# A change to a kernel

A Trainium2 kernel in raw Bass. Each change is traced through the code before it is run; then its result is given, and at the end why.

## The inputs

The reference program's inputs, by name, type and shape:

~~~text
x: float32 [6250, 256]
src: int32 [100000]
dst: int32 [100000]
L0_gnn_W: float32 [4, 64, 256]
L0_gnn_att: float32 [4, 128]
L0_mix_Wqkv: float32 [256, 768]
L0_mix_Wout: float32 [256, 256]
L0_mix_gamma: float32 [256]
L0_ffn_W_gat: float32 [256, 16]
L0_ffn_att_src: float32 [4, 4]
L0_ffn_att_dst: float32 [4, 4]
L0_ffn_b_gat: float32 [16]
L0_ffn_ln_gamma: float32 [16]
L0_ffn_ln_beta: float32 [16]
L0_ffn_W1: float32 [4, 256, 512]
L0_ffn_b1: float32 [4, 512]
L0_ffn_W2: float32 [4, 512, 256]
L0_ffn_b2: float32 [4, 256]
L0_ffn_edge_index: int32 [2, 131072]
~~~

## The kernel

This version passes the check below. Parts that the changes do not touch are left out, as marked.

~~~python
from contextlib import ExitStack
import concourse.bass as bass
from concourse import mybir
P = 128
N = 6250
NT = (N + P - 1) // P
NPAD = NT * P
LAST = N - (NT - 1) * P
D = 256
H = 4
EPS = 1e-5
NEG = -1.0e30
NOWHERE = 1 << 20
NS = NT + 1
MIX_HEADS, MIX_DIM = 8, 32
# ... lines 16 to 18 left out
V_ROW = 2 * (P + 1)
KV_EARLY = 39
# ... lines 21 to 37 left out
GNN = Graph("gnn", 100000, 784, 14, 256, 0.01, 28, 4, 4)
FFN = Graph("ffn", 131072, 1024, 16, 16, 0.2, 32, 2, 1)
# ... lines 40 to 63 left out
class Kernel:
# ... lines 65 to 69 left out
    def sb(self, stack, name, shape, dt=F32):
        return stack.enter_context(self.nc.sbuf_tensor(f"{self.part}_{name}", list(shape), dt))
    def several(self, stack, name, *shapes):
        sizes = [1] * len(shapes)
        for n, shape in enumerate(shapes):
            for d in shape[1:]:
                sizes[n] *= d
        whole, at, views = self.sb(stack, name, [P, sum(sizes)]), 0, []
        for shape, size in zip(shapes, sizes):
            view = whole[0:shape[0], at:at + size]
            if len(shape) == 3:
                view = view.rearrange("p (a b) -> p a b", b=shape[2])
            elif len(shape) == 4:
                view = view.rearrange("p (a b c) -> p a b c", b=shape[2], c=shape[3])
            views.append(view)
            at += size
        return views
    def ps(self, stack, name, shape, dt=F32):
        return stack.enter_context(self.nc.psum_tensor(f"{self.part}_{name}", list(shape), dt))
    def sem(self, stack, name):
        sem = self.nc.alloc_semaphore(f"{self.part}_{name}")
        if stack not in self.sems:
            self.sems[stack] = []
            stack.callback(self.clear_sems, stack)
        self.sems[stack].append(sem)
        return sem
# ... lines 96 to 98 left out
    def dram(self, name, shape, dt=F32):
        t = self.nc.dram_tensor(name, list(shape), dt, kind="Internal").ap()
        self.scratch[name] = t
        return t
    def setup(self):
# ... lines 104 to 109 left out
        self.tile_at = self.sb(keep, "tile_at", [P, NS])
        self.node_at = self.sb(keep, "node_at", [P, NS])
        self.ones_half = self.sb(keep, "ones_half", [P, 1], BF16)
        self.start_rows = {g.name: self.sb(keep, f"start_rows_{g.name}", [P, NT + 1, 1 + H]) for g in (GNN, FFN)}
        self.ed = {name: rows[:, 0:NT, 1:1 + H] for name, rows in self.start_rows.items()}
        self.seg_at = {g.name: self.sb(keep, f"seg_at_{g.name}", [P, NT + 1], I32) for g in (GNN, FFN)}
        self.end_at = {g.name: self.sb(keep, f"end_at_{g.name}", [P, NT], I32) for g in (GNN, FFN)}
        self.mend_at = {g.name: self.sb(keep, f"mend_at_{g.name}", [P, 1], I32) for g in (GNN, FFN)}
        self.whole_neg = {g.name: self.sb(keep, f"whole_neg_{g.name}", [P, 1]) for g in (GNN, FFN)}
        self.row_first = {g.name: self.sb(keep, f"row_first_{g.name}", [P, 1]) for g in (GNN, FFN)}
# ... lines 120 to 126 stand in the diff
        self.seg_dram = {g.name: self.dram(f"seg_{g.name}", [P * g.width, 1 + H]) for g in (GNN, FFN)}
        self.state_dram = {g.name: self.dram(f"state_{g.name}", [P * g.width + 1, g.state]) for g in (GNN, FFN)}
        ident, ones, lane, tile_at, node_at = self.ident, self.ones, self.lane, self.tile_at, self.node_at
        with ExitStack() as here:
            lane_i = self.sb(here, "lane_i", [P, P], I32)
            tile_i, node_i = self.sb(here, "tile_i", [P, NS], I32), self.sb(here, "node_i", [P, NS], I32)
            counted = self.sem(here, "counted")
            block = here.enter_context(nc.Block())
            @block.gpsimd
            def _(pool):
                pool.iota(lane_i[:, :], pattern=[[1, P]], base=0, channel_multiplier=0)
                pool.iota(tile_i[:, :], pattern=[[P, NS]], base=0, channel_multiplier=0)
                pool.iota(node_i[:, :], pattern=[[P, NS]], base=0, channel_multiplier=1).then_inc(counted, 1)
# ... lines 140 to 160 left out
    def search_few(self, g, stack):
        return self.sb(stack, f"few_{g.name}", [P, NS, g.width // g.sample])
    def search_parts(self, g, stack):
        S, B = g.width // g.sample, g.sample
# ... lines 165 to 170 left out
        (first_made, rows_counted, at_row_ready, samples_in, at_block_ready, blocks_in, base_ready, shifted,
         taken, places_ready) = (self.sem(stack, f"{name}_{n}") for n in names)
        class Steps:
            placed, next_taken = places_ready, taken
            def dve_first(dve, later):
                dve.tensor_scalar(bound[:, :], self.tile_at[:, :], -1.0, self.row_first[g.name][:, 0:1], ALU.mult, ALU.add)
                dve.drain()
                dve.tensor_tensor(later[:, :, :], self.lane[:, :].unsqueeze(1).to_broadcast([P, NS, P]),
                                  bound[:, :].unsqueeze(2).to_broadcast([P, NS, P]), ALU.is_gt).then_inc(first_made, 1)
            def pe_first(pe, later, out):
                pe.wait_ge(first_made, 1)
# ... lines 182 to 187 stand in the diff
                dve.drain()
                dve.tensor_copy(at_row[:, :], row[:, :]).then_inc(at_row_ready, 1)
            def pool_samples(pool, few):
                bound = pool.to_reg(P - 1)
                pool.wait_ge(at_row_ready, 1)
                for t in range(NS):
                    pool.indirect_dma_start(out=few[:, t, :], out_offset=None, in_=self.sample_dram[g.name][:, :],
                                            in_offset=bass.IndirectOffsetOnAxis(ap=at_row[:, t:t + 1], axis=0),
                                            bounds_check=bound, oob_is_err=False).then_inc(samples_in, 16)
            def dve_blocks(dve, few):
                dve.wait_ge(samples_in, 16 * NS)
# ... lines 199 to 214 left out
            def dve_base(dve, few):
                dve.wait_ge(blocks_in, 16 * NS)
# ... lines 217 to 221 left out
            def pe_next(pe, out):
                pe.wait_ge(base_ready, 1)
                pe.matmul(out[:, 0:NT], self.next_node[:, :], base[:, 0:NT], start=True, stop=False)
                pe.matmul(out[:, 0:NT], self.next_tile[:, :], base[:, 1:NS], start=False, stop=True).then_inc(shifted, 1)
            def dve_places(dve, following):
                dve.drain()
                dve.wait_ge(shifted, 1)
# ... lines 229 to 246 left out
    def kv_parts(self, stack):
        v_row = self.sb(stack, "v_row", [P, 2, V_ROW])
        names = ("v_ones", "kv_made", "kv_taken", "pad_set")
        v_ones, kv_made, kv_taken, pad_set = (self.sem(stack, n) for n in names)
        v_out = [self.sem(stack, f"v_out{s}") for s in range(2)]
        xt, wqkv, K = self.xt_all, self.wqkv, self.X
        def columns(s):
            return v_row[:, s, :].rearrange("p (j c) -> p j c", j=2)
        class Steps:
            def dve_ones(dve):
                for s in range(2):
                    ins = dve.memset(columns(s)[:, :, P:P + 1], 1.0)
                ins.then_inc(v_ones, 1)
            def dve_pad(dve):
# ... lines 261 to 266 stand in the diff
                if t >= 2:
                    pe.wait_ge(kv_taken, t - 1)
                for k in range(2):
                    mm = pe.matmul(out[:, t % 2, :], xt[:, t, k, :], wqkv[:, k, D:3 * D], start=(k == 0), stop=(k == 1))
                mm.then_inc(kv_made, 1)
            def act_kv(act, t, made):
# ... lines 273 to 276 left out
                if t >= 2:
                    act.wait_ge(v_out[t % 2], 16 * (t // 2))
# ... lines 279 to 281 left out
                act.activation(K[0:rows, t, :], made[0:rows, t % 2, 0:D], ACT.Copy).then_inc(kv_taken, 1)
            def sp_v(sp, t):
                sp.wait_ge(kv_taken, t + 1)
                sp.dma_start(self.v_dram[t * P:(t + 1) * P, :], v_row[:, t % 2, :]).then_inc(v_out[t % 2], 16)
            def sp_end(sp):
                for s in range(2):
                    sp.wait_ge(v_out[s], 16 * ((NT + 1 - s) // 2))
        return Steps
    def sort_parts(self, stack):
        io = self.io
        W, HALF = FFN.width, FFN.width // 2
# ... lines 293 to 298 left out
        few = self.sb(stack, "few_keys", [P, W // FFN.sample])
        tp = self.ps(stack, "sort_tp", [P, 2, HALF])
        placed, loaded, ready, turned, back, sorted_ready, tables_out = \
            (self.sem(stack, f"sort_{n}") for n in ("placed", "loaded", "ready", "turned", "back", "sorted_ready", "tables_out"))
# ... lines 303 to 314 left out
        at, _ = turned_buffers()
        class Steps:
# ... lines 317 to 333 left out
            def dve_stages(dve):
# ... lines 335 to 386 left out
                for k in range(ROW_BITS + 1, top + 1):
# ... lines 388 to 396 left out
                    for bit in bits_here:
                        if bit == bits_here[0] or bit == 0:
                            for h in range(2):
                                if bit == bits_here[0]:
                                    dve.wait_ge(back, (n - 1) * 2 + h + 1)
                                ins = compare(now, half(h), 1 << bit)
                                if bit == 0:
                                    ins.then_inc(ready, 1)
# ... lines 405 to 439 left out
            def sp_tables(sp):
# ... lines 441 to 443 left out
                sp.dma_start(self.sample_dram["ffn"][:, :], few[:, :]).then_inc(tables_out, 16)
                sp.wait_ge(tables_out, 32)
        return Steps
    def project(self, kv, kv_done, parts):
        nc, io = self.nc, self.io
        ident = self.ident
        X, xt = self.X, self.xt_all
        full = GNN.edges // GNN.width
        LOADS = NT // 7
        with ExitStack() as here:
            dst_i, edges = self.sb(here, "dst_i", [P, GNN.width], I32), self.sb(here, "sorted_dst", [P, GNN.width])
            few = self.sb(here, "few_dst", [P, GNN.width // GNN.sample])
            later = self.sb(here, "later", [P, NS, P], BF16)
# ... lines 457 to 473 left out
            find, found_few = self.search_parts(GNN, here), self.search_few(GNN, here)
            tp, pz = self.ps(here, "tp", [P, 2, 512]), self.ps(here, "pz", [P, 2, 512])
            pkv = self.ps(here, "pkv", [P, 2, 512])
# ... lines 477 to 506 left out
            def _(sp):
# ... lines 508 to 512 left out
                def load_x(g):
                    a, tiles = g * 7, (7 if g < LOADS - 1 else 6)
# ... lines 515 to 591 left out
            def _(pe):
# ... lines 593 to 618 left out
                for what, n in plan():
# ... lines 620 to 623 left out
                    elif what == "kv":
                        if n == 0:
                            pe.wait_ge(find.next_taken, 1)
# ... lines 627 to 632 left out
            def _(act):
# ... lines 634 to 641 left out
                def copy_turned(t):
                    act.wait_ge(turned, t + 1)
                    act.activation(xt[:, t, :, :].rearrange("p k n -> p (k n)"), tp[:, t % 2, 0:D], ACT.Copy).then_inc(xt_ready, 1)
                def copy_z(t):
                    act.wait_ge(projected, t + 1)
# ... lines 647 to 652 left out
                for k in range(2):
                    act.activation(wz[:, k, 0:D], pz[:, k, 0:D], ACT.Copy)
                    ins = act.activation(wz[:, k, D:D + 2 * H], tp[:, k, 0:2 * H], ACT.Copy)
                ins.then_inc(w_ready, 1)
# ... lines 657 to 674 left out
            def _(dve):
# ... lines 676 to 691 left out
                dve.tensor_copy(few[:, :], edges[:, :].rearrange("p (s b) -> p s b", b=GNN.sample)[:, :, 0]).then_inc(dst_ready, 1)
# ... lines 693 to 723 left out
                for k in stages:
                    if k == ROW_BITS + 2 and next(stages) == k:
# ... lines 726 to 729 left out
                        for u in range(GNN.slots):
                            dve.tensor_copy(parts.idx[:, u, :], self.edge_src["gnn"][:, u * GNN.chunk:(u + 1) * GNN.chunk]) \
                               .then_inc(parts.idx_ready, 1)
# ... lines 733 to 743 left out
    def starts_parts(self, g, mine, pa, pb):
        W = g.width
# ... lines 746 to 748 left out
        (seg, same, last, chain, carry_in, lastt, ramp, row_at, until, joined, whole, diag, whole_row) = self.several(
            mine, "start_parts",
            [P, W, 1 + H],
            [P, W],
            [P, H],
            [H, P + 1],
# ... lines 755 to 766 left out
        seg_loaded, last_ready, spread, chained, turned, ramps, carry_taken = (self.sem(mine, n) for n in names)
        class Steps:
# ... lines 769 to 775 left out
            def sp_end(sp):
                sp.wait_ge(seg_loaded, 16)
            def dve_all(dve):
                dve.wait_ge(ramps, 1)
                dve.tensor_copy(ramp[:, :], ramp_i)
                dve.tensor_copy(row_at[:, :], row_i[:, :])
                dve.wait_ge(seg_loaded, 16)
                dve.tensor_scalar(neg[:, :], seg[:, :, 0], NEG, None, ALU.mult)
                dve.tensor_scalar(same[:, :], seg[:, :, 0], -1.0, 1.0, ALU.mult, ALU.add)
                dve.tensor_reduce(whole[:, :], seg[:, :, 0], AX, ALU.max)
                dve.drain()
                dve.tensor_scalar(whole[:, :], whole[:, :], -1.0, 1.0, ALU.mult, ALU.add)
                for h in range(H):
                    dve.tensor_tensor_scan(ed[:, h, :], same[:, :], seg[:, :, 1 + h], 0.0, ALU.mult, ALU.add)
                dve.drain()
                dve.tensor_copy(last[:, :], ed[:, :, W - 1])
                dve.tensor_scalar(whole_neg[:, :], whole[:, :], -NEG, NEG, ALU.mult, ALU.add)
                dve.tensor_scalar(diag[:, :], ident[:, :], whole[:, 0:1], None, ALU.mult)
                dve.drain()
                dve.sem_inc(last_ready, 1)
                dve.tensor_tensor(ramp[:, :], ramp[:, :], seg[:, :, 0], ALU.mult)
                dve.tensor_scalar(joined[:, :], seg[:, 0, 0:1], -1.0, 1.0, ALU.mult, ALU.add)
                dve.drain()
                dve.tensor_reduce(until[:, :], ramp[:, :], AX, ALU.min)
                dve.drain()
                dve.tensor_tensor(until[:, :], until[:, :], row_at[:, :], ALU.add)
                dve.drain()
                dve.tensor_scalar(until[:, :], until[:, :], -float(NOWHERE), None, ALU.add)
                dve.drain()
                dve.tensor_tensor(until[:, :], until[:, :], joined[:, :], ALU.mult)
                dve.drain()
                dve.tensor_scalar(self.mend_at[g.name][:, :], until[:, :], float(NOWHERE), None, ALU.add)
                dve.wait_ge(spread, 1)
                dve.tensor_copy(whole_row[:, :], pb[0:H, :])
                dve.tensor_copy(lastt[:, :], pa[0:H, :])
                dve.memset(chain[:, 0:1], 0.0)
                dve.drain()
                dve.tensor_tensor_scan(chain[:, 1:P + 1], whole_row[:, :], lastt[:, :], 0.0, ALU.mult, ALU.add).then_inc(chained, 1)
                dve.wait_ge(turned, 1)
                dve.tensor_copy(carry_in[:, :], pa[:, 0:H]).then_inc(carry_taken, 1)
                dve.drain()
                for h in range(H):
                    dve.tensor_tensor_scan(ed[:, h, :], same[:, :], seg[:, :, 1 + h], carry_in[:, h:h + 1], ALU.mult, ALU.add)
            def pe_last(pe):
                pe.wait_ge(last_ready, 1)
                pe.transpose(pa[0:H, :], last[:, :], ident[:, :])
                pe.matmul(pb[0:H, :], ones[:, 0:H], diag[:, :], start=True, stop=True).then_inc(spread, 1)
            def pe_chain(pe):
                pe.wait_ge(chained, 1)
                pe.transpose(pa[:, 0:H], chain[:, 0:P], ident[0:H, 0:H]).then_inc(turned, 1)
        return Steps
# ... lines 827 to 844 stand in the diff
                begun.pool_ramps(pool)
                find.pool_samples(pool, few)
# ... lines 847 to 870 stand in the diff
                mm.then_inc(k_turned, 1)
                pe.wait_ge(k_diag, 1)
# ... lines 873 to 878 stand in the diff
                    kv.act_kv(act, t, pkv)
                for g in range(groups):
                    act.wait_ge(shifted, g + 1)
                    part = K[:, g * 7:(g + 1) * 7, :]
                    act.activation(part, part, ACT.Exp).then_inc(k_exp, 1)
            @block.vector
# ... lines 885 to 892 stand in the diff
                    kv.dve_taken(dve, t)
                    dve.tensor_tensor(km[:, :], km[:, :], K[:, t, :], ALU.max)
                dve.drain()
                dve.sem_inc(km_ready, 1)
                dve.wait_ge(k_turned, 1)
                dve.tensor_reduce(kcol[:, :], tp[:, :, 0:P], AX, ALU.max)
                dve.drain()
                for k in range(2):
                    ins = dve.tensor_scalar(kdiag[:, k, :], ident[:, :], kcol[:, k:k + 1], None, ALU.mult)
                ins.then_inc(k_diag, 1)
                dve.wait_ge(k_spread, 1)
                dve.tensor_copy(kmax[:, :], spread[:, 0, 0:D])
                dve.drain()
# ... lines 906 to 912 stand in the diff
            idx = self.sb(stack, "idx", [P, g.slots, g.chunk], I32)
            idx_ready, gather_begun = self.sem(sems, "idx_ready"), self.sem(sems, "gather_begun")
            gathered = [self.sem(sems, f"gathered{s}") for s in range(g.slots)]
        return Parts
    def first_gathers(self, pool, parts, bound, c):
        pool.wait_ge(parts.idx_ready, c + 1)
        pool.sem_inc(parts.gather_begun, 1)
        for t in range(GNN.chunk):
            pool.indirect_dma_start(
                out=parts.got[:, c, t, :], out_offset=None, in_=self.row_dram["gnn"][:, :],
                in_offset=bass.IndirectOffsetOnAxis(ap=parts.idx[:, c, t:t + 1], axis=0),
                bounds_check=bound, oob_is_err=False).then_inc(parts.gathered[c], 16)
    def chunk_parts(self, g, stack, fin, finm, parts):
        W, T, C, R, S, K = g.width, g.chunk, g.cols, g.row, g.state, g.per_head
        Q, KQ, SLOTS = g.passes, g.per_head // g.passes, g.slots
# ... lines 928 to 930 left out
        (e, m, dl, pm) = self.several(
            stack, "chunk_parts",
            [P, H, T],
            [P, 2, H, T + 1],
            [P, H, T + 1],
            [P, H, T])
# ... lines 937 to 947 left out
        logits_ready, w_ready, r_ready, weighed, scanned, carried, m_taken, rows_ready = (self.sem(stack, n) for n in names)
        idx_ready, gather_begun, gathered = parts.idx_ready, parts.gather_begun, parts.gathered
        last_weighed = self.sem(stack, "last_weighed")
        stored = [self.sem(stack, f"stored{s}") for s in range(2)]
# ... lines 952 to 956 left out
        class Steps:
            def pool_gather(pool, bound, c, i, u):
                pool.wait_ge(idx_ready, c + 1)
                if not first(i):
                    pool.wait_ge(weighed, c - (SLOTS - 1))
                    if g is GNN:
                        pool.wait_ge(last_weighed, c - (SLOTS - 1))
# ... lines 964 to 998 left out
            def act_exps(act, c, u):
                s = u % 2
                act.wait_ge(logits_ready, c + 1)
                act.activation(w[:, :, :], pm[:, :, :], ACT.Exp).then_inc(w_ready, 1)
# ... lines 1003 to 1008 left out
                act.activation(idx[:, u, :], src[:, bass.ds((c + SLOTS) * T, T)], ACT.Copy).then_inc(idx_ready, 1)
            def dve_weigh(dve, c, u):
# ... lines 1011 to 1014 left out
                for h in range(H - 1 if g is GNN else H):
                    mine = got[:, u, :, h * K:(h + 1) * K]
                    ins = dve.tensor_tensor(of_head(h, s).rearrange("p q k t -> p t q k"), mine.rearrange("p t (q k) -> p t q k", q=Q),
                                            w[:, h, :].unsqueeze(2).unsqueeze(3).to_broadcast([P, T, Q, KQ]), ALU.mult)
                ins.then_inc(weighed, 1)
                dve.drain()
            def act_weigh(act, c, u):
                s, h = u % 2, H - 1
                act.wait_ge(r_ready, c + 1)
                for t in range(T):
                    ins = act.activation(of_head(h, s)[:, :, :, t], got[:, u, t, h * K:(h + 1) * K].rearrange("p (q k) -> p q k", q=Q),
                                         ACT.Copy, scale=y[:, s, C + h, t + 1:t + 2])
                ins.then_inc(last_weighed, 1)
            def dve_scan(dve, c, s):
# ... lines 1029 to 1033 left out
                for q in range(Q):
                    a, b = q * RC, (q + 1) * RC + (H if q == Q - 1 else 0)
                    some = y[:, s, a:b, :].rearrange("p c t -> p (c t)")
                    ins = dve.tensor_tensor_scan(some, r[s][:, 0:b - a, :].rearrange("p c t -> p (c t)"), some, 0.0, ALU.mult, ALU.add)
                ins.then_inc(scanned, 1)
# ... lines 1039 to 1042 left out
            def act_rows(act, c, i, s):
# ... lines 1044 to 1053 left out
                for q in range(Q):
                    of_pass = y[:, s, q * RC:(q + 1) * RC, 1:T + 1].rearrange("p (h k) t -> p h k t", h=H)
                    ins = act.activation(out[:, q, :, :, :], of_pass, ACT.Copy)
                ins.then_inc(rows_ready, 1)
# ... lines 1058 to 1060 left out
            def sp_end(sp):
                for s in range(2):
                    sp.wait_ge(stored[s], 16 * (g.chunks // 2))
# ... lines 1064 to 1068 left out
    def carry(self, g, fin, finm, nodes=None):
        nc = self.nc
        C, S, K = g.cols, g.state, g.per_head
        ident, ones, whole_neg, state_dram = self.ident, self.ones, self.whole_neg[g.name], self.state_dram[g.name]
        with ExitStack() as mine:
            groups = [(a, min(a + P, C)) for a in range(0, C, P)] + [(C, C + H)]
# ... lines 1075 to 1088 left out
            ends, parts = self.several(mine, "mend_parts", [P, S], [P, 2, H])
            mend_at = self.mend_at[g.name]
            pa, pb, pc = (self.ps(mine, n, [P, 512]) for n in ("pa", "pb", "pc"))
            names = ("sel_made", "diag_ready", "spread", "max_ready", "f_ready", "f_turned", "fin_ready", "fin_turned", "run_ready",
                     "run_turned", "ends_clear", "ends_in", "parts_ready", "parts_exp", "mended", "ends_out")
            (sel_made, diag_ready, spread, max_ready, f_ready, f_turned, fin_ready, fin_turned, run_ready, run_turned,
             ends_clear, ends_in, parts_ready, parts_exp, mended, ends_out) = (self.sem(mine, n) for n in names)
# ... lines 1096 to 1118 left out
            def _(pe):
# ... lines 1120 to 1125 left out
                pe.transpose(pc[:, H:2 * H], f1[:, :], ident[0:H, 0:H]).then_inc(f_turned, 1)
# ... lines 1127 to 1133 left out
                pe.wait_ge(run_ready, len(groups))
# ... lines 1135 to 1142 left out
            def _(dve):
# ... lines 1144 to 1173 left out
                dve.tensor_tensor(fin[:, C:C + H], fin[:, C:C + H], f1c[:, :], ALU.mult).then_inc(fin_ready, 1)
# ... lines 1175 to 1186 left out
                for n, state in enumerate((ends, table)):
                    by_head = state[:, 0:C].rearrange("p (h k) -> p h k", k=K)
                    dve.tensor_tensor(by_head, by_head, heads(parts[:, n, :], K), ALU.mult)
                    dve.tensor_tensor(state[:, C:C + H], state[:, C:C + H], parts[:, n, :], ALU.mult)
                dve.drain()
                dve.tensor_tensor(ends[:, 0:C + H], ends[:, 0:C + H], table[:, 0:C + H], ALU.add).then_inc(mended, 1)
            @block.scalar
            def _(act):
                act.wait_ge(max_ready, 1)
                act.activation(f0[:, :], f0[:, :], ACT.Exp)
# ... lines 1197 to 1222 stand in the diff
                [P, 2, D + 6],
# ... lines 1224 to 1235 stand in the diff
            def in_quads(eng, head, tail, step):
                for c in range(head * 4):
                    step(c, c // 4, c % 4, c // 2)
                with eng.Fori(head, tail) as b:
                    for u in range(4):
                        step(b * 4 + u, b, u, b * 2 + u // 2)
                for c in range(tail * 4, quads * 4):
                    step(c, c // 4, c % 4, c // 2)
            def has(c, lag, last=NT - 1):
                return not isinstance(c, int) or 0 <= c - lag <= last
            def by_head(ap):
                return ap.rearrange("p (h d) -> p h d", d=MIX_DIM)
            def each(ap):
                return ap.unsqueeze(2).to_broadcast([P, MIX_HEADS, MIX_DIM])
# ... lines 1250 to 1252 left out
            def _(pool):
                bound = pool.to_reg(NPAD - 1)
                def step(c, b, u, i):
                    if not (isinstance(c, int) and c < GATHERED_EARLY):
                        edge.pool_gather(pool, bound, c, b, u)
                in_quads(pool, 1, quads, step)
            @block.sync
# ... lines 1260 to 1279 stand in the diff
                            sp.wait_ge(projected, c - 5)
                        t = c - 2
                        sp.dma_start(xt[:, (u + 2) % 4, :], self.xt_dram[bass.ds(t, 1), :, :].rearrange("a p f -> p (a f)")) \
                          .then_inc(xt_in[(u + 2) % 4], 16)
                    if has(c, LAG):
                        sp.wait_ge(measured, c - LAG + 1)
                        sp.dma_start(self.mix_dram[rows_of(c - LAG), :], out[:, 1 - s, :]).then_inc(mix_out[1 - s], 16)
                in_quads(sp, 3, 12, step)
                edge.sp_end(sp)
                sp.wait_ge(w_in, 32)
                for s in range(2):
# ... lines 1291 to 1306 stand in the diff
                pe.wait_ge(ctxt_ready, 1)
                pe.wait_ge(w_in, 32)
                for j in range(2):
                    mm = pe.matmul(pm[:, j * D:(j + 1) * D], ctxt[:, j, :], wout[:, j, :], start=True, stop=True)
                mm.then_inc(cw_made, 1)
                def project_q(t, slot, loads):
                    pe.wait_ge(xt_in[slot], loads)
                    if not first(t):
                        pe.wait_ge(q_shifted, t)
                    for k in range(2):
                        mm = pe.matmul(pq[:, 0:D], xt[:, slot, k * P:(k + 1) * P], wq[:, k, :], start=(k == 0), stop=(k == 1))
                    mm.then_inc(projected, 1)
                def tile(t, slot, loads, more):
# ... lines 1320 to 1322 left out
                    if first(t):
                        pe.wait_ge(cw_ready, 1)
# ... lines 1325 to 1341 left out
            def _(act):
                def copy_turned(t):
# ... lines 1344 to 1346 left out
                    act.activation(qt[:, :], pm[:, 0:D], ACT.Copy).then_inc(qt_ready, 1)
                def copy_out(t, s, i):
# ... lines 1349 to 1351 left out
                    act.activation(out[:, s, 0:D], pm[:, D:2 * D], ACT.Copy).then_inc(out_ready, 1)
                def step(c, b, u, i):
# ... lines 1354 to 1357 left out
                    if has(c, LAG):
                        t = c - LAG
                        act.wait_ge(q_shifted, t + 1)
                        act.activation(q[:, 1 - s, :], q[:, 1 - s, :], ACT.Exp).then_inc(q_exp, 1)
# ... lines 1362 to 1365 left out
                    if has(c, LAG + 1):
                        copy_out(c - LAG - 1, s, i - 4)
                    if isinstance(c, int) and c == LAG - 1:
                        act.wait_ge(ctx_turned, 1)
                        act.activation(ctxt[:, :, :].rearrange("p j c -> p (j c)"), pq[:, 0:D], ACT.Copy).then_inc(ctxt_ready, 1)
                        act.wait_ge(cw_made, 1)
                        act.activation(cw[:, :, :].rearrange("p j c -> p (j c)"), pm[:, :], ACT.Copy).then_inc(cw_ready, 1)
                in_quads(act, 3, quads, step)
                copy_turned(NT - 1)
                edge.act_rows(act, GNN.chunks - 1, GNN.chunks // 2 - 1, 1)
# ... lines 1376 to 1395 stand in the diff
                    dve.drain()
                    if not (isinstance(t, int) and t < 2):
                        dve.wait_ge(q_turned, t - 1)
                    dve.tensor_tensor(by_head(q[:, s, :]), by_head(pq[:, 0:D]), each(mx[:, :]), ALU.subtract).then_inc(q_shifted, 1)
                def normalise_q(t, s):
                    dve.wait_ge(q_exp, t + 1)
                    dve.tensor_reduce(sm[:, :], by_head(q[:, s, :]), AX, ALU.add)
                    dve.drain()
                    dve.reciprocal(sm[:, :], sm[:, :])
                    dve.drain()
                    dve.tensor_tensor(by_head(q[:, s, :]), by_head(q[:, s, :]), each(sm[:, :]), ALU.mult).then_inc(q_ready, 1)
# ... lines 1407 to 1411 left out
                def step(c, b, u, i):
                    s = u % 2
                    edge.dve_logits(dve, c, b, u)
                    if has(c, LAG):
                        shift_q(c - LAG, 1 - s)
                    if not first(c):
                        edge.dve_scan(dve, c - 1, 1 - s)
                    edge.dve_weigh(dve, c, u)
                    if has(c, LAG):
# ... lines 1421 to 1428 stand in the diff
                measure(NT - 2, 1, (NT - 2) // 2)
                measure(NT - 1, 0, (NT - 1) // 2)
    def node_loads(self, stack):
        io, G, X = self.io, 7, self.X
        groups = NT // G
        mix = self.sb(stack, "mix", [P, 2, G, D + 6])
        cleared = self.sem(stack, "cleared")
        x_in = [self.sem(stack, f"x_in{q}") for q in range(groups)]
        rows_in = [self.sem(stack, f"rows_in{s}") for s in range(2)]
        class Steps:
# ... lines 1439 to 1443 left out
            def sp_first(sp):
                for q in range(groups):
                    a, tiles = q * G, (G if q < groups - 1 else G - 1)
# ... lines 1447 to 1451 left out
                sp.dma_start(X[0:LAST, NT - 1, :], io["x"][(NT - 1) * P:N, :]).then_inc(x_in[groups - 1], 16)
# ... lines 1453 to 1455 left out
    def nodes_gnn(self, mean, rstd, find, nodes):
        nc, io = self.nc, self.io
        g = GNN
        C, S, K = g.cols, g.state, g.per_head
        G = 7
        groups = NT // G
        X = self.X
        with ExitStack() as here:
            st = self.sb(here, "st", [P, 2, G, S])
            mix, x_in, rows_in = nodes.rows, nodes.x_ready, nodes.rows_ready
            few = self.search_few(FFN, here)
# ... lines 1467 to 1480 left out
            gamma_in, taken, eps_set, measured, root_made, scale_ready, levelled, mix_used, vars_ready, root_again = \
                (self.sem(here, n) for n in names)
            got = [self.sem(here, f"got{s}") for s in range(2)]
# ... lines 1484 to 1505 left out
            def _(act):
# ... lines 1507 to 1512 left out
                for q in range(groups):
# ... lines 1514 to 1516 left out
                    for u in range(G):
                        t = q * G + u
                        ins = act.activation(mix[:, s, u, 0:D], mix[:, s, u, 0:D], ACT.Identity, bias=shift[:, t:t + 1], scale=scale[:, t:t + 1])
                    ins.then_inc(levelled, 1)
# ... lines 1521 to 1525 left out
            def _(dve):
# ... lines 1527 to 1546 left out
                for q in range(groups):
# ... lines 1548 to 1553 left out
                    dve.tensor_tensor(by_head(ya[:, :, :]), by_head(st[:, s, :, 0:C]),
                                      den[:, :, :].unsqueeze(3).to_broadcast([P, G, H, K]), ALU.mult).then_inc(taken, 1)
# ... lines 1556 to 1561 left out
                    dve.wait_ge(x_in[q], 16 if q < groups - 1 else 32)
# ... lines 1563 to 1579 left out
    def ffn_and_experts(self, fin, finm, xt_all):
# ... lines 1581 to 1588 left out
        with ExitStack() as here:
# ... lines 1590 to 1596 left out
            w_loaded, hid_made, hid_ready, out_made, out_used = (self.sem(here, n) for n in names)
            y_out = self.sem(here, "y_out")
            edge = self.chunk_parts(FFN, here, fin, finm, self.gather_parts(FFN, here, here))
            begun = self.starts_parts(FFN, here, po[:, 3, 0:P], po[:, 3, P:2 * P])
# ... lines 1601 to 1734 left out
    def finish(self, own_h, own_m, out):
        nc, io = self.nc, self.io
        g = FFN
        C, S, K = g.cols, g.state, g.per_head
        G = FFN_BLOCK
        groups = NT // G
        PARTS = ((0, 3), (3, groups))
        with ExitStack() as here:
# ... lines 1743 to 1772 left out
            def tiles(part):
# ... lines 1774 to 1809 left out
            def _(dve):
# ... lines 1811 to 1826 left out
                def merge(q):
                    at = slice(q * G, (q + 1) * G)
                    theirs, mine = d[:, q % 2, 0, :, :], d[:, q % 2, 1, :, :]
# ... lines 1830 to 1887 left out
                def combine(b):
                    s = b % Y_SLOTS
                    dve.wait_ge(self.fin_y_in[s], 16 * (b // Y_SLOTS) + 16)
                    for e in range(EXPERTS):
                        for t in range(G):
                            ins = dve.scalar_tensor_tensor(x[:, b * G + t, :], yv[:, s, t, e, :], gate[:, b * G + t, e:e + 1],
# ... lines 1894 to 1896 left out
                    ins.then_inc(ready, 1)
# ... lines 1898 to 1911 left out
    def project_ffn(self, own, own_m, xt_all, mean, rstd):
# ... lines 1913 to 1915 left out
        with ExitStack() as here:
# ... lines 1917 to 1923 left out
            (att_clear, w_loaded, w_turned, wt_ready, w_made, w_ready, xn_ready, turned, xt_ready, projected, evac, starts_out, x_stored, stored) = \
                (self.sem(here, n) for n in names)
# ... lines 1926 to 1929 left out
            def _(sp):
# ... lines 1931 to 1938 left out
                for q in range(NT // 7):
                    a = q * 7
                    sp.wait_ge(evac, a + 7)
                    sp.dma_start(self.row_dram["ffn"][a * P:(a + 7) * P, :].rearrange("(t p) c -> p t c", p=P),
                                 own[:, a:a + 7, 0:FFN.row]).then_inc(stored, 16)
# ... lines 1944 to 1946 left out
            def _(pool):
                self.scatter_starts(FFN, pool, starts_out, lambda t: pool.wait_ge(evac, t + 1))
            @block.tensor
            def _(pe):
# ... lines 1951 to 1966 left out
                def products(t):
# ... lines 1968 to 1972 left out
                    mm.then_inc(projected, 1)
# ... lines 1974 to 1979 left out
            def _(act):
                act.wait_ge(w_turned, 1)
                for k in range(2):
                    ins = act.activation(wt[:, k, :], tp[0:C, k, 0:P], ACT.Copy)
                ins.then_inc(wt_ready, 1)
                act.wait_ge(w_made, 1)
                for k in range(2):
                    ins = act.activation(w[:, k, C:C + 2 * H], pw[:, k * 2 * H:(k + 1) * 2 * H], ACT.Copy)
                ins.then_inc(w_ready, 1)
# ... lines 1989 to 1991 left out
                def copy_products(t):
                    act.wait_ge(projected, t + 1)
# ... lines 1994 to 2014 left out
    def run(self, out):
        def begin(part):
            self.part = part
        with self.keep:
# ... lines 2019 to 2021 left out
            with ExitStack() as later:
                mean, rstd = self.several(later, "rows_norm", [P, NT], [P, NT])
                fin, finm = self.several(later, "last_states", [P, GNN.cols + H], [P, H])
                begin("search")
                find = self.search_parts(FFN, later)
                with ExitStack() as mine:
                    begin("edges")
                    self.edge_src["gnn"] = self.sb(mine, "src_gnn", [P, GNN.width + GNN.slots * GNN.chunk], I32)
                    self.edge_tiles(GNN, mine)
                    parts = self.gather_parts(GNN, mine, later)
# ... lines 2032 to 2037 stand in the diff
                        kv = self.kv_parts(with_k)
# ... lines 2039 to 2047 stand in the diff
                with ExitStack() as with_xt:
                    xt_all = self.sb(with_xt, "xt_all", [P, 2, NPAD])
                    with ExitStack() as with_x:
                        begin("x_again")
                        self.X = self.sb(with_x, "X", [P, NT, D])
                        nodes = self.node_loads(with_x)
                        begin("carry_gnn")
                        self.carry(GNN, fin, finm, nodes)
                        begin("nodes_gnn")
                        self.nodes_gnn(mean, rstd, find, nodes)
                        begin("project_ffn")
                        self.project_ffn(own, own_m, xt_all, mean, rstd)
                    with ExitStack() as mine:
                        begin("edges_ffn")
                        self.edge_tiles(FFN, mine)
                        last, last_m = fin[:, 0:FFN.cols + H], finm
# ... lines 2064 to 2090 left out
~~~

## The check

Each version is built for the chip and then run in the instruction-level simulator with its race detector on. The run must end, and the outputs must be finite and agree with the reference within bounds. A version can fail by a data race, a semaphore race, a deadlock, NaN or inf, wrong values, a read of memory that it has not written, or a refusal by the build. The simulator fills memory that was never written with NaN and refuses most reads of bytes that still belong to an earlier tile.

## Change 1, to the kernel above

~~~diff
--- before.py
+++ after.py
@@ -120,7 +120,7 @@
         self.edge_src = {"ffn": self.sb(keep, "src_ffn", [P, FFN.width + FFN.slots * FFN.chunk], I32)}
         self.row_dram = {"gnn": self.dram("gnn_rows", [NPAD, GNN.row]), "ffn": self.dram("ffn_rows", [NPAD, FFN.row])}
         self.xt_dram = self.dram("xt", [NT, P, 2 * P])
-        self.e_dram, self.v_dram = self.dram("k_exps", [NPAD, D]), self.dram("v_rows", [NPAD, V_ROW])
+        self.v_dram = self.dram("v_rows", [NPAD, V_ROW])
         self.mix_dram = self.dram("mix_rows", [NPAD, D + 6])
         self.block_dram = {g.name: self.dram(f"blocks_{g.name}", [P * g.width // g.sample, g.sample]) for g in (GNN, FFN)}
         self.sample_dram = {g.name: self.dram(f"samples_{g.name}", [P, g.width // g.sample]) for g in (GNN, FFN)}
@@ -182,6 +182,8 @@
                 for t in range(NS):
                     mm = pe.matmul(out[:, t:t + 1], later[:, t, :], self.ones_half[:, :], start=True, stop=True)
                 mm.then_inc(rows_counted, 1)
+            def sp_counted(sp):
+                sp.wait_ge(rows_counted, 1)
             def dve_rows(dve, counts):
                 dve.wait_ge(rows_counted, 1)
                 dve.tensor_scalar(row[:, :], counts[:, 0:NS], -1.0, 0.0, ALU.add, ALU.max)
@@ -261,6 +263,11 @@
                 dve.memset(K[P - 32:P, NT - 1, :], NEG).then_inc(pad_set, 1)
             def pool_done(pool, t):
                 pool.wait_ge(kv_made, t + 1)
+            def pe_all_taken(pe):
+                pe.wait_ge(kv_taken, NT)
+            def sp_stored(sp, tiles):
+                for s in range(2):
+                    sp.wait_ge(v_out[s], 16 * ((tiles + 1 - s) // 2))
             def dve_taken(dve, t):
                 dve.wait_ge(kv_taken, t + 1)
             def pe_kv(pe, t, out):
@@ -827,18 +834,24 @@
     def edge_tiles(self, g, stack):
         self.neg = self.sb(stack, "neg", [P, g.width])
         self.ed_edge = self.sb(stack, "ed_edge", [P, H, g.width])
-    def key_exps(self, kv, kv_done, stack, find):
+    def key_context(self, kv, kv_done, stack, find, context):
         nc = self.nc
         ident, ones, K = self.ident, self.ones, self.X
-        groups = NT // 7
+        groups, GT, SLOTS = NT // 7, 4, 2
+        loads = (NT + GT - 1) // GT
         with ExitStack() as mine:
-            few, later = self.search_few(FFN, mine), self.sb(mine, "later", [P, NS, P], BF16)
+            few = self.search_few(FFN, mine)
+            with ExitStack() as counting:
+                later = self.sb(counting, "later", [P, NS, P], BF16)
+            v_in = self.sb(mine, "v_in", [P, SLOTS, GT, V_ROW])
             pa, pb = self.ps(mine, "pa", [P, P]), self.ps(mine, "pb", [P, P])
             begun = self.starts_parts(GNN, mine, pa, pb)
-            (km, kdiag, kmax, kcol) = self.several(mine, "kmax_parts", [P, D], [P, 2, P], [P, D], [P, 2])
+            (km, kdiag, kmax, kcol, bmask, rden) = self.several(
+                mine, "kmax_parts", [P, D], [P, 2, P], [P, D], [P, 2], [P, P], [P, 2])
             pkv, tp, spread = (self.ps(mine, n, [P, 2, 512]) for n in ("pkv", "tp", "spread"))
-            names = ("km_ready", "k_turned", "k_diag", "k_spread", "shifted", "k_exp", "e_out")
-            km_ready, k_turned, k_diag, k_spread, shifted, k_exp, e_out = (self.sem(mine, n) for n in names)
+            names = ("km_ready", "k_turned", "k_diag", "k_spread", "shifted", "k_exp", "summed")
+            km_ready, k_turned, k_diag, k_spread, shifted, k_exp, summed = (self.sem(mine, n) for n in names)
+            v_back = [self.sem(mine, f"v_back{s}") for s in range(SLOTS)]
             block = mine.enter_context(nc.Block())
             @block.gpsimd
             def _(pool):
@@ -847,24 +860,26 @@
             @block.sync
             def _(sp):
                 begun.sp_load(sp)
+                def load_v(g):
+                    n = min(GT, NT - g * GT)
+                    kv.sp_stored(sp, g * GT + n)
+                    if g >= SLOTS:
+                        sp.wait_ge(summed, g - SLOTS + 1)
+                    sp.dma_start(v_in[:, g % SLOTS, 0:n, :],
+                                 self.v_dram[g * GT * P:(g * GT + n) * P, :].rearrange("(t p) d -> p t d", p=P)).then_inc(v_back[g % SLOTS], 16)
                 for t in range(kv_done, NT):
                     kv.sp_v(sp, t)
-                for g in range(groups):
-                    sp.wait_ge(k_exp, g + 1)
-                    sp.dma_start(self.e_dram[g * 7 * P:(g + 1) * 7 * P, :].rearrange("(t p) d -> p t d", p=P),
-                                 K[:, g * 7:(g + 1) * 7, :]).then_inc(e_out, 16)
-                kv.sp_end(sp)
+                find.sp_counted(sp)
+                for g in range(loads):
+                    load_v(g)
                 begun.sp_end(sp)
-                sp.wait_ge(e_out, 16 * groups)
             @block.tensor
             def _(pe):
+                for t in range(kv_done, kv_done + 3):
+                    kv.pe_kv(pe, t, pkv)
                 find.pe_first(pe, later, spread[:, 1, :])
-                for t in range(kv_done, NT):
+                for t in range(kv_done + 3, NT):
                     kv.pe_kv(pe, t, pkv)
-                    if t == kv_done + 5:
-                        begun.pe_last(pe)
-                    elif t == kv_done + 7:
-                        begun.pe_chain(pe)
                 pe.wait_ge(km_ready, 1)
                 for k in range(2):
                     mm = pe.transpose(tp[:, k, 0:P], km[:, k * P:(k + 1) * P], ident[:, :])
@@ -873,6 +888,21 @@
                 for k in range(2):
                     mm = pe.matmul(spread[:, 0, k * P:(k + 1) * P], ones[:, :], kdiag[:, k, :], start=True, stop=True)
                 mm.then_inc(k_spread, 1)
+                kv.pe_all_taken(pe)
+                for g in range(loads):
+                    pe.wait_ge(v_back[g % SLOTS], 16 * (g // SLOTS + 1))
+                    for t in range(g * GT, min(g * GT + GT, NT)):
+                        if t % 7 == 0:
+                            pe.wait_ge(k_exp, t // 7 + 1)
+                        for j in range(2):
+                            mm = pe.matmul(pkv[:, j, 0:P + 1], K[:, t, j * P:(j + 1) * P],
+                                           v_in[:, g % SLOTS, t % GT, j * (P + 1):(j + 1) * (P + 1)],
+                                           start=(t == 0), stop=(t == NT - 1))
+                    mm.then_inc(summed, 1)
+                    if g == 6:
+                        begun.pe_last(pe)
+                    elif g == 8:
+                        begun.pe_chain(pe)
             @block.scalar
             def _(act):
                 for t in range(kv_done, NT):
@@ -885,8 +915,12 @@
             def _(dve):
                 kv.dve_pad(dve)
                 find.dve_first(dve, later)
+                dve.memset(bmask[:, :], 0.0)
+                dve.drain()
+                for a in range(P // MIX_DIM):
+                    b = slice(a * MIX_DIM, (a + 1) * MIX_DIM)
+                    dve.memset(bmask[b, b], MIX_DIM ** -0.5)
                 find.dve_rows(dve, spread[:, 1, :])
-                begun.dve_all(dve)
                 dve.tensor_reduce(km[:, :], K[:, 0:kv_done, :].rearrange("p t c -> p c t"), AX, ALU.max)
                 for t in range(kv_done, NT):
                     dve.drain()
@@ -906,7 +940,14 @@
                 for g in range(groups):
                     part = K[:, g * 7:(g + 1) * 7, :]
                     dve.tensor_tensor(part, part, kmax[:, :].unsqueeze(1).to_broadcast([P, 7, D]), ALU.subtract).then_inc(shifted, 1)
+                begun.dve_all(dve)
                 find.dve_blocks(dve, few)
+                dve.wait_ge(summed, loads)
+                for j in range(2):
+                    dve.reciprocal(rden[:, j:j + 1], pkv[:, j, P:P + 1])
+                dve.drain()
+                for j in range(2):
+                    dve.scalar_tensor_tensor(context[:, j, :], pkv[:, j, 0:P], rden[:, j:j + 1], bmask[:, :], ALU.mult, ALU.mult)
     def gather_parts(self, g, stack, sems):
         class Parts:
             got = self.sb(stack, "got", [P, g.slots, g.chunk, g.row])
@@ -1197,26 +1238,20 @@
                 act.activation(f1[:, :], f1[:, :], ACT.Exp).then_inc(f_ready, 1)
                 act.wait_ge(parts_ready, 1)
                 act.activation(parts[:, :, :], parts[:, :, :], ACT.Exp).then_inc(parts_exp, 1)
-    def gnn_edges(self, fin, finm, parts):
+    def gnn_edges(self, fin, finm, parts, ctx):
         nc, io = self.nc, self.io
         ident = self.ident
-        LAG, SLOTS, GT = 7, 2, 4
-        groups = (NT + GT - 1) // GT
-        SCALE = MIX_DIM ** -0.5
+        LAG = 7
         quads = GNN.chunks // 4
         assert quads * 4 == GNN.chunks and LAG + NT == GNN.chunks
         with ExitStack() as here:
             edge = self.chunk_parts(GNN, here, fin, finm, parts)
-            e_in, v_in = self.sb(here, "e_in", [P, SLOTS, GT, D]), self.sb(here, "v_in", [P, SLOTS, GT, V_ROW])
-            (wq, wout, cw, bmask, ctx, ctxt, rden, xt, q, qt, out, mx, sm) = self.several(
+            (wq, wout, cw, ctxt, xt, q, qt, out, mx, sm) = self.several(
                 here, "mix_parts",
                 [P, 2, D],
                 [P, 2, D],
                 [P, 2, D],
-                [P, P],
                 [P, 2, P],
-                [P, 2, P],
-                [P, 2],
                 [P, 4, D],
                 [P, 2, D],
                 [P, D],
@@ -1224,12 +1259,10 @@
                 [P, MIX_HEADS],
                 [P, MIX_HEADS])
             pq, pm = self.ps(here, "pq", [P, 512]), self.ps(here, "pm", [P, 512])
-            pc = [pq, pm]
-            names = ("w_in", "summed", "ctx_ready", "ctx_turned", "ctxt_ready", "cw_made", "cw_ready", "projected", "q_shifted", "q_exp",
+            names = ("w_in", "ctx_turned", "ctxt_ready", "cw_made", "cw_ready", "projected", "q_shifted", "q_exp",
                      "q_ready", "q_turned", "qt_ready", "mixed", "out_ready", "measured")
-            (w_in, summed, ctx_ready, ctx_turned, ctxt_ready, cw_made, cw_ready, projected, q_shifted, q_exp,
+            (w_in, ctx_turned, ctxt_ready, cw_made, cw_ready, projected, q_shifted, q_exp,
              q_ready, q_turned, qt_ready, mixed, out_ready, measured) = (self.sem(here, n) for n in names)
-            ev_in = [self.sem(here, f"ev_in{s}") for s in range(SLOTS)]
             xt_in = [self.sem(here, f"xt_in{u}") for u in range(4)]
             mix_out = [self.sem(here, f"mix_out{s}") for s in range(2)]
             block = here.enter_context(nc.Block())
@@ -1260,20 +1293,8 @@
             def _(sp):
                 sp.dma_start(wq[:, :, :], io["L0_mix_Wqkv"][:, 0:D].rearrange("(k p) c -> p k c", p=P)).then_inc(w_in, 16)
                 sp.dma_start(wout[:, :, :], io["L0_mix_Wout"].rearrange("(k p) c -> p k c", p=P)).then_inc(w_in, 16)
-                def load_ev(g):
-                    if g >= SLOTS:
-                        sp.wait_ge(summed, g - SLOTS + 1)
-                    n = min(GT, NT - g * GT)
-                    at = slice(g * GT * P, (g * GT + n) * P)
-                    sp.dma_start(e_in[:, g % SLOTS, 0:n, :], self.e_dram[at, :].rearrange("(t p) d -> p t d", p=P)).then_inc(ev_in[g % SLOTS], 16)
-                    sp.dma_start(v_in[:, g % SLOTS, 0:n, :], self.v_dram[at, :].rearrange("(t p) d -> p t d", p=P)).then_inc(ev_in[g % SLOTS], 16)
-                for g in range(8):
-                    load_ev(g)
                 def step(c, b, u, i):
                     s = u % 2
-                    if isinstance(c, int) and c == 1:
-                        for g in range(8, groups):
-                            load_ev(g)
                     edge.sp_store(sp, c, s)
                     if has(c, 2):
                         if has(c, 6):
@@ -1291,16 +1312,6 @@
                     sp.wait_ge(mix_out[s], 16 * ((NT + 1 - s) // 2))
             @block.tensor
             def _(pe):
-                for g in range(groups):
-                    s = g % SLOTS
-                    pe.wait_ge(ev_in[s], 32 * (g // SLOTS + 1))
-                    last = min(GT, NT - g * GT) - 1
-                    for u in range(last + 1):
-                        for j in range(2):
-                            mm = pe.matmul(pc[j][:, 0:P + 1], e_in[:, s, u, j * P:(j + 1) * P], v_in[:, s, u, j * (P + 1):(j + 1) * (P + 1)],
-                                           start=(g == 0 and u == 0), stop=(g == groups - 1 and u == last))
-                    mm.then_inc(summed, 1)
-                pe.wait_ge(ctx_ready, 1)
                 for j in range(2):
                     mm = pe.transpose(pq[:, j * P:(j + 1) * P], ctx[:, j, :], ident[:, :])
                 mm.then_inc(ctx_turned, 1)
@@ -1376,20 +1387,7 @@
                 copy_out(NT - 1, 0, GNN.chunks // 2 - 4)
             @block.vector
             def _(dve):
-                dve.memset(bmask[:, :], 0.0)
-                dve.drain()
-                for a in range(P // MIX_DIM):
-                    b = slice(a * MIX_DIM, (a + 1) * MIX_DIM)
-                    dve.memset(bmask[b, b], SCALE)
                 edge.dve_start(dve)
-                def context():
-                    dve.wait_ge(summed, groups)
-                    for j in range(2):
-                        dve.reciprocal(rden[:, j:j + 1], pc[j][:, P:P + 1])
-                    dve.drain()
-                    for j in range(2):
-                        ins = dve.scalar_tensor_tensor(ctx[:, j, :], pc[j][:, 0:P], rden[:, j:j + 1], bmask[:, :], ALU.mult, ALU.mult)
-                    ins.then_inc(ctx_ready, 1)
                 def shift_q(t, s):
                     dve.wait_ge(projected, t + 1)
                     dve.tensor_reduce(mx[:, :], by_head(pq[:, 0:D]), AX, ALU.max)
@@ -1421,8 +1419,6 @@
                         normalise_q(c - LAG, 1 - s)
                     if has(c, LAG + 2):
                         measure(c - LAG - 2, 1 - s, i - 5 if s == 0 else i - 4)
-                    if isinstance(c, int) and c == LAG - 1:
-                        context()
                 in_quads(dve, 3, quads, step)
                 edge.dve_scan(dve, GNN.chunks - 1, 1)
                 edge.dve_end(dve)
@@ -2032,6 +2028,7 @@
                     shared = parts.got[:, :, :, :].rearrange("p u t r -> p (u t r)")
                     self.xt_all = shared[:, 0:NT * D].rearrange("p (t k n) -> p t k n", k=2, n=P)
                     self.wqkv = shared[:, NT * D:NT * D + 6 * D].rearrange("p (k c) -> p k c", k=2)
+                    context = self.sb(mine, "context", [P, 2, P])
                     with ExitStack() as with_k:
                         begin("rows")
                         self.X = self.sb(with_k, "X", [P, NT, D])
@@ -2039,9 +2036,9 @@
                         begin("project")
                         self.project(kv, KV_EARLY, parts)
                         begin("keys")
-                        self.key_exps(kv, KV_EARLY, mine, find)
+                        self.key_context(kv, KV_EARLY, mine, find, context)
                     begin("stage1")
-                    self.gnn_edges(fin, finm, parts)
+                    self.gnn_edges(fin, finm, parts, context)
                 own, own_m = self.several(later, "by_node", [P, NT, FFN.cols + 2 * H], [P, NT, H])
                 own_h = own[:, :, 0:FFN.cols]
                 begin("ffn")
~~~

### Trace

1. The hunks, in order.
   - `e_dram` goes and `v_dram` stays.
   - `sp_counted` is new, a wait on `rows_counted`.
   - `pe_all_taken` and `sp_stored` are new, waits on `kv_taken` and `v_out`.
   - `key_exps` becomes `key_context`. `later` sits in its own stack `counting`, `v_in` [P, 2, 4, 258] follows, and `bmask`, `rden`, `summed` and `v_back` are new.
   - The SP queue loads V back instead of storing exps.
   - PE runs three `pe_kv` before `pe_first`, then accumulates K by V in `pkv`. `pe_last` and `pe_chain` move to g == 6 and g == 8.
   - DVE builds `bmask`, runs `dve_all` later, and writes `context`.
   - `gnn_edges` loses `e_in`, `v_in`, `bmask`, `ctx`, `rden`, their semaphores and loops, and takes `ctx`.
   - `run` allocates `context` in `mine` and passes it.

2. Trip counts. N = 6250 gives NT = 49, NS = 50. `loads` = (49 + 3) // 4 = 13, and the last load has n = 49 - 48 = 1. `sp_stored` waits: g = 0 has tiles = 4, so 32 and 32. g = 6 has tiles = 28, so 224 and 224. g = 12 has tiles = 49, so 16*25 = 400 and 16*24 = 384. Those last values equal the `sp_end` values, so removing `kv.sp_end` loses no final wait. Could `v_out[0]` reach 32 through a later store's part increments? ACT waits `v_out[t % 2]` for 16*(t//2) before refilling a `v_row` slot, so store t completes before store t+2 issues. Closed.

3. `v_in` slot reuse. Load g = 2 waits `summed` >= 1, incremented by the last matmul of g = 0. Load 12 waits `summed` >= 11, the end of group 10, same slot 0. PE waits `v_back[g % 2]` at 16*(g//2 + 1): 16, 16, 32, up to 112 for g = 12. One slot has one load in flight, because load g+2 waits on PE, which already waited for load g. No mixed counts.

4. PSUM. `pkv` is [P, 2, 512] fp32, one 2 KiB bank per j, so each accumulation group has its own bank. `start=(t == 0)` clears only its bank. The final reads by ACT of `pkv` finish before PE restarts there, by `pe.wait_ge(kv_taken, NT)`. DVE reads after `dve.wait_ge(summed, loads)`. `pa` and `pb` are separate tensors and `pe_last` writes those. The totals of `pa`, `pb`, `pkv`, `tp`, `spread` are 1+1+2+2+2 = 8 banks at most. Legal.

5. Can the moved `dve_all` deadlock? DVE issues seven shifts, then `dve_all`, which increments `last_ready` and waits `spread`. PE reaches `pe_last` after g = 6, tiles to 27, needing `k_exp` >= 4; ACT needs only `shifted`, already given. SP needs `summed`, from PE. Then `pe_chain` after g = 8 waits `chained`, which DVE gives after `spread`. The sum ends without DVE's help. No cycle. At the start, PE's three `pe_kv` need `kv_taken`, from ACT, which needs `v_out`, from SP; `sp_v` calls precede `sp_counted`. No cycle either.

6. Operands. `reciprocal` and `scalar_tensor_tensor` read one PSUM tensor each, the others in SBUF; the Trainium skill's PSUM page allows one PSUM tensor input for VectorE. `bmask` memsets start at partitions 0, 32, 64, 96, after a drain behind the zero fill. `rden` is drained before use as scalar. `context` is written by DVE in this block and read by PE in the block of `gnn_edges`, as `ctx`. The removed `ctx_ready` wait is replaced by the end of the block. PE writes `pq` with the transposes before `ctxt_ready`, and `project_q` follows. Nothing else writes it.

7. Addresses of the keys phase. `later` is [P, 50, 128] BF16, 12800 bytes per partition. It is entered in `counting`, which closes at once, so its space is free while its handle is still used by `dve_first` and `pe_first`. `v_in` is 2*4*258*4 = 8256 bytes and takes the start of that space. What orders its writes? `find.sp_counted(sp)` waits `rows_counted`, incremented by the last of the PE matmuls that read `later`, before any `load_v`. For `v_in` this is ordered.

8. Is 8256 enough to cover all of `later`? No: 12800 - 8256 = 4544 bytes remain, and the next SBUF allocations fall there. The next call is `starts_parts(GNN, mine, pa, pb)`; `pa` and `pb` are PSUM. Its `several` allocates one tensor "start_parts" whose first view is `seg`, [P, 784, 5] fp32, 15680 bytes. With nothing before it, `seg` begins at offset 8256 of `later` and overlaps its last 4544 bytes, roughly t = 32 (8256/256 = 32.25) to 49.

9. Is the load of `seg` ordered after the counting? The SP queue begins with `begun.sp_load(sp)`, before the `sp_v` loop and before `find.sp_counted(sp)`. The body of `sp_load` is left out; `seg_loaded` reaches 16 by it. In the old version `later` had its own live space, so that routine needed no wait on `first_made` or `rows_counted`, and the diff adds none; `starts_parts` takes no `find`. DVE meanwhile runs `dve_pad` and then `dve_first`, which writes all of `later`, and PE reads `later[:, t, :]` only after three `pe_kv`. Neither waits `seg_loaded`; DVE waits it only inside `dve_all`, much later. So the DMA write of `seg`, the DVE write of `later` and the PE reads share bytes without order.

10. Could lines 746 to 748 or 755 to 766, left out, shift this? An allocation ahead of `seg` smaller than 4544 bytes still leaves overlap. The ramp inputs are likewise written by `begun.pool_ramps(pool)`, first on the Pool queue, ahead of any count. Only a large unseen tensor written late would avoid it, and nothing printed shows one.

11. Weighing. Waits, counts, banks and the context hand-over hold. The reuse of `later` is guarded only for `v_in`, while `start_parts` also lands on it and is loaded at the head of SP. This needs no rare schedule: no ordering exists at all, so the race detector meets it in the first part of the keys block. Damaged counts or damaged `seg` values would be a consequence and come later. The forecast is a data race in SBUF between the `seg` load and the use of `later`.

Verdict before the run: it fails with a data race (chance of passing: 10 in 100).

### Result

The version failed with a data race.

~~~text
RaceCondition: Single-core race (core 0)
WRITE(keys_later) without proper synchronization with prior op WRITE(keys_start_parts) that updates keys_seg_loaded to 16, but this WRITE only waited on keys_seg_loaded >= 0 since its last clear or decrement (1 increments before that are not counted). The prior op is SDMA packets on HWDGE queue of SP (qSPDynamicHW) engines 0,1,2,3,4,5,6,7,8,9,10,11,12,13,14,15 (#135 on engine 0).
Prior Instruction I-2817 :  SP DMACopy out=[dt.float32@keys_start_parts_set:[[6013, 128], [1, 3920]]] in=[dt.float32@seg_gnn_set:[[3920, 128], [1, 3920]]] queue=qSPDynamicHW mode=Copy oob_is_err=True cce_op=AluOpType.bypass single_packet=False ant_dge_precooked=True  update:S[keys_seg_loaded]+=16
Current Instruction I-3165 : DVE TensorTensor out=[dt.bfloat16@keys_later_set:[[6400, 128], [1, 6400]]] in=[dt.float32@setup_lane_set:[[128, 128], [0, 50], [1, 128]], dt.float32@search_search_ffn_set:[[450, 128], [1, 50], [0, 128]]] op=AluOpType.is_gt  update:S[search_search_ffn_first_made]++1
~~~

## Trying a fix

Steps 8 and 9 found it: `keys_start_parts` is the SP DMA that takes `keys_seg_loaded` to 16, and `keys_later`, pitch 6400 BF16, is what `dve_first` writes without a wait on it. Only tensors written after `rows_counted` may cover `later`; `few`, gated by `at_row_ready`, is one.

~~~diff
--- before.py
+++ after.py
@@ -841,7 +841,7 @@
         loads = (NT + GT - 1) // GT
         with ExitStack() as mine:
-            few = self.search_few(FFN, mine)
             with ExitStack() as counting:
                 later = self.sb(counting, "later", [P, NS, P], BF16)
+            few = self.search_few(FFN, mine)
             v_in = self.sb(mine, "v_in", [P, SLOTS, GT, V_ROW])
             pa, pb = self.ps(mine, "pa", [P, P]), self.ps(mine, "pb", [P, P])
~~~

`few` and `v_in` now cover `later`: if the sample of FFN is 32, as is likely, they take 6400 + 8256 = 14656 bytes against 12800, so `start_parts` begins beyond it. `pool_samples` waits `at_row_ready`, which follows `rows_counted`; `load_v` follows `sp_counted`. The space total is unchanged. The risks are that reading of the Graph fields and a second fault that the early stop hid, in the context sum or its hand-over. Chance of passing: 87 in 100.

The patched version passed the check.

`keys_start_parts` is the tensor that the SP DMA writes, not the DMA itself. The run confirms the new order of allocation for this schedule; the patched version was not run on a chip. It cures the fault and adds no wait: `few` and `v_in`, both written after the counting, now cover `later`. The sample of 32 was a guess at left-out lines; 23 columns of `few` would already suffice for the missing 4544 bytes. It gives up no overlap and no part of the change, and no other printed place needs the same repair.

## Why change 1 failed

The rule comes from the message: a write over bytes of an earlier DMA write must be ordered after that DMA's completion. A wait of DVE on `seg_loaded` would give that order here, but DVE would then overwrite loaded `seg` values that are still needed; the tensor that takes over the bytes has to be written after the last use of `later`. Before the change `later` stayed live in `mine`, so nothing shared its bytes.

On a chip the results could be wrong: the Trainium skill's architecture page calls unsynchronised access to the same memory by independent engines a real hazard. Comparison values in `later` can overwrite landed `seg` data, or a late DMA can spoil them before PE counts. Not run on a chip.

The trace in hindsight. Steps 7 to 9 decided it, and they hold. One sentence of step 5 is false: "The sum ends without DVE's help." PE's queue stops inside the sum, at `pe_last` after g == 6 for `last_ready` and at `pe_chain` after g == 8 for `chained`, and DVE gives both. There is still no cycle, because DVE waits for `summed` only after `dve_all`. Steps 8 to 10 rested on left-out lines: the body of `sp_load` and any allocation ahead of `start_parts`. The message settles that the two buffers overlap and that the load had no order with DVE's write. Where the ramp inputs of step 10 lie is not printed, and that remark stays a guess. The trace named no second fault, and the patched version showed none.

To carry over. When a buffer's scope is closed early so that a later one can reuse its bytes, compare the sizes per partition to find every following allocation that takes some of those bytes, and check for each that its first write is ordered, directly or through other waits, after the old buffer's last use.
